# A change to a kernel

A Trainium2 kernel in raw Bass. Each change is traced through the code before it is run; then its result is given, and at the end why.

## The inputs

From the reference program:

~~~python
kernel_name = 'mk_xattn_ffn_d1_seqx_r4_555d32'
~~~

The reference program's inputs, by name, type and shape:

~~~text
x: float32 [4, 512, 512]
ctx_512: float32 [4, 512, 128]
L0_xattn_Wq: float32 [128, 128]
L0_xattn_Wk: float32 [128, 128]
L0_xattn_gamma_raw: float32 []
L0_ffn_gate_w: float32 [8, 512]
L0_ffn_w1: float32 [8, 352, 512]
L0_ffn_w2: float32 [8, 512, 352]
L0_ffn_w3: float32 [8, 352, 512]
L0_ffn_sw1: float32 [352, 512]
L0_ffn_sw2: float32 [512, 352]
L0_ffn_sw3: float32 [352, 512]
L0_ffn_expert_bias: float32 [8]
~~~

## The kernel

This version passes the check below. Parts that the changes do not touch are left out, as marked.

~~~python
from contextlib import ExitStack
import concourse.bass as bass
from concourse import mybir
ALU = mybir.AluOpType
ACT = mybir.ActivationFunctionType
AX = mybir.AxisListType
F32 = mybir.dt.float32
BF16 = mybir.dt.bfloat16
U32 = mybir.dt.uint32
I32 = mybir.dt.int32
P = 128
NB = 4
N = 512
D = 512
DC = 128
TOK = NB * N
TB = N // P
NT = NB * TB
DK = D // P
E = 8
HID = 352
HC = [(c, min(P, HID - c)) for c in range(0, HID, P)]
NH = len(HC)
TOPK_ATT = int(N * 0.3)
ROUNDS = (TOPK_ATT - 1) // 8
SIM_SCALE = 1.0 / (32.0 ** 0.5 * 4.0)
EPS = 1e-5
NEG = -3.0e38
GUESS = (0.35, 0.52, 0.70)
COUNTS = 3
AIM = float(TOPK_ATT - 4)
LEAST, MOST = float(TOPK_ATT - 8), float(TOPK_ATT - 1)
SLOTS = 2
REGION = TOK + P
U = 4
NR = -(-(TOK * SLOTS // P + E - 1) // U) * U
IDLE = NR - TOK * SLOTS // P
ROWS = E * REGION + IDLE * P
def xattn_moe_kernel(nc, x, ctxT, wqT, wkT, gamma, gate_wT, w1T, w3T, w2T, sw1T, sw3T, sw2T, bias, out):
    xs_dram = nc.dram_tensor("xs_sorted", (ROWS, D), BF16, kind="Internal").ap()
    ro_dram = nc.dram_tensor("routed_out", (NR * P, D), BF16, kind="Internal").ap()
    with ExitStack() as ctx:
        def sb(name, shape, dt=F32):
            return ctx.enter_context(nc.sbuf_tensor(name, shape, dt))
        def sem(name):
            return ctx.enter_context(nc.semaphore(name))
        bank = [ctx.enter_context(nc.psum_tensor(f"bank{i}", [P, 512], F32)) for i in range(8)]
# ... lines 48 to 53 left out
        ew1 = sb("ew1", [P, E, DK * HID], BF16)
        ew3 = sb("ew3", [P, E, DK * HID], BF16)
        ew2 = sb("ew2", [P, E, NH * D], BF16)
        xr = sb("xr", [P, NT, D])
        hT = sb("hT", [P, 2, N])
        qT = sb("qT", [P, N])
        kT = sb("kT", [P, N])
        S = sb("S", [P, 2, TB, N])
        A = sb("A", [P, TB, N])
        y = sb("y", [P, TB, D])
        yT = sb("yT", [P, 2, DK, N])
        work = sb("work", [P, 2, N])
        junk = sb("junk", [P, N], BF16)
        junka = sb("junka", [P, N], BF16)
        sil = sb("sil", [P, 2, N])
        hsh = sb("hsh", [P, NH, N])
        xs = sb("xs", [P, 2, SLOTS, D], BF16)
        zrow = sb("zrow", [P, D], BF16)
        ident = sb("ident", [P, P])
        identb = sb("identb", [P, P], BF16)
        before = sb("before", [P, P], BF16)
        onesb = sb("onesb", [P, P], BF16)
        iota8 = sb("iota8", [P, E])
        iotap = sb("iotap", [P, 1])
        ebase = sb("ebase", [P, E])
        tri8 = sb("tri8", [P, E, E])
        k128 = sb("k128", [P, TOK // P])
        tnum = sb("tnum", [1, NR])
        mhalf = sb("mhalf", [P, TB])
        gam = sb("gam", [P, 4])
# ... lines 84 to 93 left out
        nm2 = sb("nm2", [P, TB])
        m8 = sb("m8", [P, TB, 8])
        bns = sb("bns", [P, TB, 6])
        mvs = sb("mvs", [P, TB, 2])
        sds = sb("sds", [P, TB])
        half = sb("half", [P, TB])
        pt = sb("pt", [P, 3, 2, TB])
        ntg = sb("ntg", [P, 3, TB])
        sgn = sb("sgn", [P, 3, TB])
        over = sb("over", [P, 2, TB], U32)
        under = sb("under", [P, 2, TB], U32)
        den = sb("den", [P, TB])
        num = sb("num", [P, TB])
        dlt = sb("dlt", [P, TB])
        bad = sb("bad", [P, TB])
        badr = sb("badr", [P, 1])
        need = sb("need", [P, TB])
        pick = sb("pick", [P, TB, 8])
        thr = sb("thr", [P, TB])
        flag = sb("flag", [1, 1], I32)
        onef = sb("onef", [P, 1])
        s8 = sb("s8", [P, 8])
        biasb = sb("biasb", [P, E])
        sc = sb("sc", [P, TB, E])
        scb = sb("scb", [P, TB, E])
        top = sb("top", [P, TB, 8])
        topi = sb("topi", [P, TB, 8], U32)
        topf = sb("topf", [P, TB, SLOTS])
# ... lines 122 to 127 left out
        Mb = sb("Mb", [P, TB, E], BF16)
        pos = sb("pos", [P, TB, E])
        posf = sb("posf", [P, SLOTS, NT])
        posu = sb("posu", [P, NT, SLOTS], U32)
        carry = sb("carry", [P, E])
        padf = sb("padf", [P, E])
        padu = sb("padu", [P, E], U32)
        cnt = sb("cnt", [P, E])
        gt = sb("gt", [P, E, TOK // P])
        ntl = sb("ntl", [P, E])
        cumm = sb("cumm", [P, E, E])
        cum = sb("cum", [P, E])
        cmp = sb("cmp", [1, NR, E])
        cmn = sb("cmn", [1, NR, E])
        et = sb("et", [1, NR])
        cprev = sb("cprev", [1, NR])
        ete = sb("ete", [1, NR])
        rowf = sb("rowf", [1, NR])
        etab = sb("etab", [1, NR], I32)
        rowtab = sb("rowtab", [1, NR], I32)
        def bf(v, shape_from, **kw):
            return v.bitcast(BF16).rearrange(shape_from, **kw)
        xin = bf(S[:, 0, 0:2, :].rearrange("p a n -> p (a n)"), "p (u d) -> p u d", u=U)
        osb = bf(S[:, 0, 2:4, :].rearrange("p a n -> p (a n)"), "p (u d) -> p u d", u=U)
        gb = bf(S[:, 1, 0:2, :].rearrange("p a n -> p (a n)"), "p (u k d) -> p u k d", u=2, k=SLOTS)
        xT = bf(S[:, 1, 2, :], "p (u c t) -> p u c t", u=2, c=DK)
# ... lines 154 to 156 left out
        qkw_in = sem("qkw_in")
        ctx_in = [sem(f"ctx_in{b}") for b in range(NB)]
        x_in = [sem(f"x_in{b}") for b in range(NB)]
        small_in = sem("small_in")
        shared_in = sem("shared_in")
# ... lines 162 to 164 left out
        const_dve = sem("const_dve")
        gamma_sig = sem("gamma_sig")
        qk_mm = sem("qk_mm")
        qk_sb = sem("qk_sb")
        sim_mm = sem("sim_mm")
        sim_sb = sem("sim_sb")
        sig_done = sem("sig_done")
        masked = sem("masked")
        var_s = sem("var_s")
        std_s = sem("std_s")
        guesses = sem("guesses")
        signs = sem("signs")
        bad_done = sem("bad_done")
        flag_mm = sem("flag_mm")
        var1 = sem("var1")
        rstd1 = sem("rstd1")
        coef1 = sem("coef1")
        xln = sem("xln")
        v_done = sem("v_done")
        at_mm = sem("at_mm")
        x2_done = sem("x2_done")
        var2 = sem("var2")
        rstd2 = sem("rstd2")
        coef2 = sem("coef2")
        y_done = sem("y_done")
# ... lines 190 to 231 left out
        def _(sp):
            sp.dma_start(wq[:, :], wqT).then_inc(qkw_in, 16)
            sp.dma_start(wk[:, :], wkT).then_inc(qkw_in, 16)
            sp.dma_start(hT[:, 0, :], ctxT[:, 0:N]).then_inc(ctx_in[0], 16)
            sp.dma_start(xr[:, 0:TB, :], x_v[:, 0:TB, :]).then_inc(x_in[0], 16)
            sp.dma_start(gam[:, 0:1], gamma.to_broadcast([P, 1])).then_inc(small_in, 16)
            sp.dma_start(biasb[:, :], bias.to_broadcast([P, E])).then_inc(small_in, 16)
            sp.dma_start(gw[:, :, :], gate_wT).then_inc(small_in, 16)
            sp.dma_start(hT[:, 1, :], ctxT[:, N:2 * N]).then_inc(ctx_in[1], 16)
            sp.dma_start(xr[:, TB:2 * TB, :], x_v[:, TB:2 * TB, :]).then_inc(x_in[1], 16)
            sp.dma_start(sw1[:, :, :], sw1T).then_inc(shared_in, 16)
# ... lines 243 to 245 left out
            for b in range(2, NB):
                sp.wait_ge(qk_mm, 2 * (b - 1))
                sp.dma_start(hT[:, b % 2, :], ctxT[:, b * N:(b + 1) * N]).then_inc(ctx_in[b], 16)
                sp.dma_start(xr[:, b * TB:(b + 1) * TB, :], x_v[:, b * TB:(b + 1) * TB, :]).then_inc(x_in[b], 16)
            sp.wait_ge(tables, 1)
# ... lines 251 to 254 left out
            def load(t, u):
                row = sp.value_load(rowtab[0:1, bass.ds(t, 1)], min_val=0, max_val=ROWS - P)
                sp.dma_start(xin[:, u, :], xs_dram[bass.ds(row, P), :]).then_inc(xin_in[u], 16)
            for u in range(U):
                load(u, u)
            with sp.Fori(1, NR // U) as it:
                for u in range(U):
                    sp.wait_ge(rx_mm, it * U + (u + 1 - U))
                    load(it * U + u, u)
            for g in range(NT):
# ... lines 265 to 268 left out
        def _(pool):
# ... lines 270 to 276 left out
            g_.memset(half[:, :], 0.5).then_inc(consts, 1)
            g_.memset(onef[:, :], 1.0).then_inc(consts, 1)
            g_.iota(iota8[:, :], [[1, E]], base=0, channel_multiplier=0,
                    allow_small_or_imprecise_dtypes=True).then_inc(consts, 1)
            g_.iota(iotap[:, :], [[0, 1]], base=0, channel_multiplier=1,
                    allow_small_or_imprecise_dtypes=True).then_inc(consts, 1)
            g_.iota(ebase[:, :], [[REGION, E]], base=0, channel_multiplier=0,
                    allow_small_or_imprecise_dtypes=True).then_inc(consts, 1)
            g_.iota(k128[:, :], [[P, TOK // P]], base=0, channel_multiplier=0,
                    allow_small_or_imprecise_dtypes=True).then_inc(consts, 1)
            g_.iota(tnum[:, :], [[1, NR]], base=0, channel_multiplier=0,
                    allow_small_or_imprecise_dtypes=True).then_inc(consts, 1)
            pool.wait_ge(const_base, 3)
            g_.affine_select(out=ident[:, :], in_=ident[:, :], compare_op=ALU.not_equal, fill=1.0,
# ... lines 291 to 299 left out
            def deviation(b):
                pool.wait_ge(var_s, b + 1)
                g_.tensor_tensor(sds[:, :], mvs[:, :, 1], half[:, :], ALU.pow).then_inc(std_s, 1)
            def inverse1(b):
                pool.wait_ge(var1, b + 1)
                g_.tensor_tensor(rs[:, :], ve[:, :], mhalf[:, :], ALU.pow).then_inc(rstd1, 1)
            def inverse2(b):
                pool.wait_ge(var2, b + 1)
                g_.tensor_tensor(rs2[:, :], ve2[:, :], mhalf[:, :], ALU.pow).then_inc(rstd2, 1)
            def weights(e):
                pool.dma_start(ew1[:, e, :], w1T[e]).then_inc(experts_in, 16)
                pool.dma_start(ew3[:, e, :], w3T[e]).then_inc(experts_in, 16)
                for c, (h0, hn) in enumerate(HC):
                    pool.dma_start(ew2[0:hn, e, c * D:(c + 1) * D], w2T[e, h0:h0 + hn, :]).then_inc(experts_in, 16)
            deviation(0)
            inverse1(0)
            for b in range(NB):
# ... lines 317 to 323 left out
                for i in range(TB):
                    g = b * TB + i
                    for k in range(SLOTS):
                        pool.wait_ge(xs_done, g * SLOTS + k + 1)
                        g_.indirect_dma_start(
                            xs_dram, bass.IndirectOffsetOnAxis(posu[:, g, k:k + 1], 0),
                            xs[:, g % 2, k, :], None).then_inc(scat[g % 2 * SLOTS + k], 16)
            pool.wait_ge(pad_idx, 1)
            for e in range(E):
                g_.indirect_dma_start(xs_dram, bass.IndirectOffsetOnAxis(padu[:, e:e + 1], 0),
                                      zrow[:, :], None).then_inc(pad_out, 16)
            pool.wait_ge(tables, 1)
            with pool.Fori(0, NR // U) as it:
                for u in range(U):
                    pool.wait_ge(ro_sb, it * U + (u + 1))
                    pool.dma_start(ro_dram[bass.ds((it * U + u) * P, P), :], osb[:, u, :]).then_inc(ro_out[u], 16)
            for s in ro_out:
                pool.wait_ge(s, 16 * (NR // U))
            pool.wait_ge(out_rows, 1)
            for g in range(NT):
# ... lines 344 to 349 left out
        def _(act):
            def qk_copy(b):
                for j, (dst, n) in enumerate(((qT, 0), (kT, 1))):
                    act.wait_ge(qk_mm, 2 * b + j + 1)
                    nc.scalar.copy(dst[:, :], bank[n][:, :]).then_inc(qk_sb, 1)
            def sim_copy(b):
                for i in range(TB):
                    g = b * TB + i
                    act.wait_ge(sim_mm, g + 1)
                    if b >= 2:
                        act.wait_ge(masked, (b - 1) * TB)
                    nc.scalar.copy(S[:, b % 2, i, :], bank[i % 2][:, :]).then_inc(sim_sb, 1)
            def sigmoids(b):
                if b >= 1:
                    act.wait_ge(at_mm, b * TB)
                    act.wait_ge(v_done, b * TB)
                for i in range(TB):
                    act.wait_ge(sim_sb, b * TB + i + 1)
                    nc.scalar.activation(A[:, i, :], S[:, b % 2, i, :], ACT.Sigmoid, scale=SIM_SCALE).then_inc(sig_done, 1)
            def norm1(b):
                act.wait_ge(coef1, b + 1)
                for i in range(TB):
                    v = xr[:, b * TB + i, :]
                    nc.scalar.activation(v, v, ACT.Identity, bias=cfb[:, i:i + 1], scale=cfa[:, i:i + 1]).then_inc(xln, 1)
            def count_guesses(b):
                act.wait_ge(guesses, b + 1)
                for j in range(3):
                    for i in range(TB):
                        if b * 3 * TB + j * TB + i >= 1:
                            act.wait_ge(signs, b * 3 * TB + j * TB + i)
                        nc.scalar.activation(junka[:, :], S[:, b % 2, i, :], ACT.Sign, bias=ntg[:, j, i:i + 1],
                                             accum_out=sgn[:, j, i:i + 1]).then_inc(signs, 1)
            def norm2(b):
                act.wait_ge(coef2, b + 1)
                if b >= 1:
                    act.wait_ge(xs_done, b * TB * SLOTS)
                    act.wait_ge(yt_mm, b * TB)
                for i in range(TB):
                    nc.scalar.activation(y[:, i, :], xr[:, b * TB + i, :], ACT.Identity,
                                         bias=nm2[:, i:i + 1], scale=rs2[:, i:i + 1]).then_inc(y_done, 1)
            def yt_copy(b):
                if b >= 2:
                    act.wait_ge(u_mm, NH * (b - 1))
                for i in range(TB):
                    act.wait_ge(yt_mm, b * TB + i + 1)
                    nc.scalar.copy(yT[:, b % 2, :, i * P:(i + 1) * P],
                                   bank[2 + i % 2][:, :].rearrange("p (c t) -> p c t", c=DK)).then_inc(yt_sb, 1)
            def scores(b):
                act.wait_ge(logit_mm, b + 1)
                if b >= 1:
                    act.wait_ge(pos_done, b)
                nc.scalar.activation(sc[:, :, :], bank[7][:, 0:TB * E].rearrange("p (t e) -> p t e", e=E),
                                     ACT.Sigmoid).then_inc(score_done, 1)
            def scaled(b):
                act.wait_ge(gates, b + 1)
                for i in range(TB):
                    g = b * TB + i
                    for k in range(SLOTS):
                        if g >= 2:
                            act.wait_ge(scat[g % 2 * SLOTS + k], 16 * (g // 2))
                        nc.scalar.activation(xs[:, g % 2, k, :], y[:, i, :], ACT.Copy,
                                             scale=gate[:, k, i:i + 1]).then_inc(xs_done, 1)
            def silu_shared(b, c):
                n, hn = b * NH + c, HC[c][1]
                act.wait_ge(g_mm, n + 1)
                if n >= 2:
                    act.wait_ge(hsh_done, n - 1)
                nc.scalar.activation(sil[0:hn, n % 2, :], bank[4][0:hn, :], ACT.Silu).then_inc(sil_done, 1)
            act.wait_ge(small_in, 48)
            nc.scalar.activation(gam[:, 1:2], gam[:, 0:1], ACT.Sigmoid).then_inc(gamma_sig, 1)
            qk_copy(0)
            sim_copy(0)
            count_guesses(0)
            sigmoids(0)
            norm1(0)
            for b in range(NB):
                if b + 1 < NB:
                    qk_copy(b + 1)
                    sim_copy(b + 1)
                if b >= 1:
                    silu_shared(b - 1, 0)
                norm2(b)
                yt_copy(b)
                scores(b)
                if b >= 1:
                    silu_shared(b - 1, 1)
                if b + 1 < NB:
                    count_guesses(b + 1)
                else:
                    scaled(b)
                if b >= 1:
                    silu_shared(b - 1, 2)
                if b + 1 < NB:
                    scaled(b)
                    sigmoids(b + 1)
                    norm1(b + 1)
            for c in range(NH):
                silu_shared(NB - 1, c)
            def silu_routed(t, u):
                act.wait_ge(rg_mm, t + 1)
                nc.scalar.activation(rsil[:, u % 2, :], bank[u % 2][:, 0:HID], ACT.Silu).then_inc(rs_done, 1)
            def out_routed(t, u):
                act.wait_ge(ro_mm, t + 1)
                nc.scalar.copy(osb[:, u % U, :], bank[6][:, :]).then_inc(ro_sb, 1)
            def step(it, u, first=False, second=False):
                t, v = it * U + u, (u - 1) % U
                if not first or u >= 2:
                    act.wait_ge(rh_done, t - 1)
                silu_routed(t, u)
                if first and u == 0:
                    return
                if u == 0 and not second:
                    act.wait_ge(ro_out[v], it * 16 - 16)
                elif u >= 1 and not first:
                    act.wait_ge(ro_out[v], it * 16)
                out_routed(t - 1, v)
            for u in range(U):
                step(0, u, first=True)
            for u in range(U):
                step(1, u, second=True)
            with act.Fori(2, NR // U) as it:
                for u in range(U):
                    step(it, u)
            act.wait_ge(ro_out[U - 1], 16 * (NR // U - 1))
            out_routed(NR - 1, U - 1)
        @block.tensor
        def _(pe):
            def project(b):
                if b == 0:
                    pe.wait_ge(qkw_in, 32)
                pe.wait_ge(ctx_in[b], 16)
                for j, w in enumerate((wq, wk)):
                    if b >= 1:
                        pe.wait_ge(sim_sb, (b - 1) * TB + 3 + j)
                    nc.tensor.matmul(bank[j][:, :], w[:, :], hT[:, b % 2, :], start=True, stop=True).then_inc(qk_mm, 1)
            def similarity(b):
                pe.wait_ge(qk_sb, 2 * b + 2)
                for i in range(TB):
                    if i >= 2:
                        pe.wait_ge(sim_sb, b * TB + i - 1)
                    nc.tensor.matmul(bank[i % 2][:, :], qT[:, i * P:(i + 1) * P], kT[:, :],
                                     start=True, stop=True).then_inc(sim_mm, 1)
            def turn_a(b):
                pe.wait_ge(masked, (b + 1) * TB)
                for i in range(TB):
                    if i >= 2:
                        pe.wait_ge(x2_done, b * TB + i - 1)
                    elif b >= 1:
                        pe.wait_ge(yt_sb, (b - 1) * TB + 3 + i)
                    for j in range(TB):
                        mm = nc.tensor.transpose(bank[2 + i % 2][:, j * P:(j + 1) * P],
                                                 A[:, j, i * P:(i + 1) * P], ident[:, :])
                    mm.then_inc(at_mm, 1)
# ... lines 503 to 513 left out
            def logits(b):
                if b >= 1:
                    pe.wait_ge(pos_done, b)
                for i in range(TB):
                    pe.wait_ge(yt_sb, b * TB + i + 1)
                    for c in range(DK):
                        mm = nc.tensor.matmul(bank[7][:, i * E:(i + 1) * E], yT[:, b % 2, c, i * P:(i + 1) * P],
                                              gw[:, c, :], start=(c == 0), stop=(c == DK - 1))
                mm.then_inc(logit_mm, 1)
            def ranks(b):
                pe.wait_ge(sel_done, b + 1)
                o = TB * E
                for i in range(TB):
                    for j in range(i + 1):
                        nc.tensor.matmul(bank[7][:, o + i * E:o + (i + 1) * E], (before if j == i else onesb)[:, :],
                                         Mb[:, j, :], start=(j == 0), stop=(j == i))
                for j in range(TB):
                    mm = nc.tensor.matmul(bank[7][:, 2 * o:2 * o + E], onesb[:, :], Mb[:, j, :],
                                          start=(j == 0), stop=(j == TB - 1))
                mm.then_inc(rank_mm, 1)
            def shared_g(b, c):
                h0, hn = HC[c]
                n = b * NH + c
                if n == 0:
                    pe.wait_ge(shared_in, 16 * (2 + NH))
                if n >= 1:
                    pe.wait_ge(sil_done, n)
                if c == 0 and b >= 1:
                    pe.wait_ge(so_add, b * TB)
                for k in range(DK):
                    mm = nc.tensor.matmul(bank[4][0:hn, :], sw1[:, k, h0:h0 + hn], yT[:, b % 2, k, :],
                                          start=(k == 0), stop=(k == DK - 1))
                mm.then_inc(g_mm, 1)
            def shared_u(b, c):
                h0, hn = HC[c]
                n = b * NH + c
                if n >= 1:
                    pe.wait_ge(hsh_done, n)
                for k in range(DK):
                    mm = nc.tensor.matmul(bank[5][0:hn, :], sw3[:, k, h0:h0 + hn], yT[:, b % 2, k, :],
                                          start=(k == 0), stop=(k == DK - 1))
                mm.then_inc(u_mm, 1)
            def shared_out(b):
                pe.wait_ge(hsh_done, (b + 1) * NH)
                for i in range(TB):
                    if i >= 2:
                        pe.wait_ge(so_add, b * TB + i - 1)
                    for c, (h0, hn) in enumerate(HC):
                        mm = nc.tensor.matmul(bank[6 - 2 * (i % 2)][:, :], hsh[0:hn, c, i * P:(i + 1) * P],
                                              sw2[0:hn, c, :], start=(c == 0), stop=(c == NH - 1))
                    mm.then_inc(so_mm, 1)
            def flag_sum(b):
                pe.wait_ge(bad_done, b + 1)
                nc.tensor.matmul(bank[7][0:1, 2 * TB * E + E:2 * TB * E + E + 1], badr[:, :], onef[:, :],
                                 start=True, stop=True).then_inc(flag_mm, 1)
            project(0)
            pe.wait_ge(const_dve, 1)
            pe.wait_ge(consts, 12)
            similarity(0)
            flag_sum(0)
            for b in range(NB):
                if b + 1 < NB:
                    project(b + 1)
                    similarity(b + 1)
                turn_a(b)
                if b >= 1:
                    shared_g(b - 1, 0)
                    shared_u(b - 1, 0)
                turn_y(b)
                logits(b)
                if b >= 1:
                    shared_g(b - 1, 1)
                ranks(b)
                if b >= 1:
                    shared_u(b - 1, 1)
                    shared_g(b - 1, 2)
                    shared_u(b - 1, 2)
                    shared_out(b - 1)
                if b + 1 < NB:
                    flag_sum(b + 1)
            for c in range(NH):
                shared_g(NB - 1, c)
                shared_u(NB - 1, c)
            shared_out(NB - 1)
            def turn_x(t, u, turn):
                pe.wait_ge(xin_in[u], turn * 16 + 16)
                for c in range(DK):
                    mm = nc.tensor.transpose(bank[2 + u % 2][:, :].bitcast(BF16)[:, c * P:(c + 1) * P],
                                             xin[:, u, c * P:(c + 1) * P], identb[:, :])
                mm.then_inc(rx_mm, 1)
            def up(e, w, dst, u):
                for k in range(DK):
                    mm = nc.tensor.matmul(dst[:, 0:HID], xT[:, u % 2, k, :], w[:, e, k * HID:(k + 1) * HID],
                                          start=(k == 0), stop=(k == DK - 1))
                return mm
            def turn_h(u):
                for c in range(NH):
                    mm = nc.tensor.transpose(bank[7][:, :].bitcast(BF16)[:, c * P:(c + 1) * P],
                                             rh[:, u % 2, c * P:(c + 1) * P], identb[:, :])
                mm.then_inc(rt_mm, 1)
            def down(e):
                for c, (h0, hn) in enumerate(HC):
                    mm = nc.tensor.matmul(bank[6][:, :], rhT[0:hn, c, :], ew2[0:hn, e, c * D:(c + 1) * D],
                                          start=(c == 0), stop=(c == NH - 1))
                mm.then_inc(ro_mm, 1)
            def expert(t):
                return pe.value_load(etab[0:1, bass.ds(t, 1)], min_val=0, max_val=E - 1)
            def step(it, u, first=False, last=False):
                t = it * U + u
                if not last:
                    if not first or u >= 1:
                        pe.wait_ge(rx_sb, t)
                    turn_x(t + 1, (u + 1) % U, it + (u + 1) // U)
                e = expert(t)
                pe.wait_ge(rx_sb, t + 1)
                if not first or u >= 2:
                    pe.wait_ge(rs_done, t - 1)
                up(e, ew1, bank[u % 2], u).then_inc(rg_mm, 1)
                if not first or u >= 1:
                    pe.wait_ge(rh_done, t)
                    if not first or u >= 2:
                        pe.wait_ge(rt_sb, t - 1)
                    turn_h(u - 1)
                up(e, ew3, bank[4 + u % 2], u).then_inc(ru_mm, 1)
                if not first or u >= 1:
                    e1 = expert(t - 1)
                    pe.wait_ge(rt_sb, t)
                    if not first or u >= 2:
                        pe.wait_ge(ro_sb, t - 1)
                    down(e1)
            pe.wait_ge(tables, 1)
            pe.wait_ge(experts_in, 16 * E * (2 + NH))
            pe.wait_ge(const_dve, 2)
            pe.wait_ge(so_add, NT)
            turn_x(0, 0, 0)
            for u in range(U):
                step(0, u, first=True)
            with pe.Fori(1, NR // U - 1) as it:
                for u in range(U):
                    step(it, u)
            for u in range(U):
                step(NR // U - 1, u, last=(u == U - 1))
            t = NR
            pe.wait_ge(rh_done, t)
            pe.wait_ge(rt_sb, t - 1)
            turn_h(U - 1)
            e1 = expert(t - 1)
            pe.wait_ge(rt_sb, t)
            pe.wait_ge(ro_sb, t - 1)
            down(e1)
        @block.vector
        def _(dve):
            steps = [0]
            def mark(ins):
                steps[0] += 1
                return ins.then_inc(dve_step, 1)
            def settle():
                dve.wait_ge(dve_step, steps[0])
            v_ = nc.vector
            def stats1(b):
                dve.wait_ge(x_in[b], 16)
                if b >= 1:
                    dve.wait_ge(xln, b * TB)
                for i in range(TB):
                    mark(v_.bn_stats(bn[:, i, :], xr[:, b * TB + i, :]))
                settle()
                for i in range(TB):
                    mark(v_.bn_aggr(mv[:, i, :], bn[:, i, :]))
                settle()
                v_.tensor_scalar(ve[:, :], mv[:, :, 1], EPS, None, ALU.add).then_inc(var1, 1)
                dve.wait_ge(rstd1, b + 1)
                mark(v_.tensor_scalar(cfa[:, :], rs[:, :], gam[:, 2:3], None, ALU.mult))
                settle()
                mark(v_.scalar_tensor_tensor(cfb[:, :], cfa[:, :], -1.0, mv[:, :, 0], ALU.mult, ALU.mult))
                settle()
                v_.tensor_scalar(cfa[:, :], cfa[:, :], 1.0, None, ALU.add).then_inc(coef1, 1)
            def search_start(b):
                for i in range(TB):
                    dve.wait_ge(sim_sb, b * TB + i + 1)
                    mark(v_.bn_stats(bns[:, i, :], S[:, b % 2, i, :]))
                settle()
                for i in range(TB - 1):
                    mark(v_.bn_aggr(mvs[:, i, :], bns[:, i, :]))
                v_.bn_aggr(mvs[:, TB - 1, :], bns[:, TB - 1, :]).then_inc(var_s, 1)
                settle()
                dve.wait_ge(std_s, b + 1)
                for j, z in enumerate(GUESS):
                    mark(v_.scalar_tensor_tensor(pt[:, j, 0, :], sds[:, :], z, mvs[:, :, 0], ALU.mult, ALU.add))
                settle()
                v_.tensor_scalar(ntg[:, :, :], pt[:, :, 0, :], -1.0, None, ALU.mult).then_inc(guesses, 1)
            def narrow():
                mid = pt[:, 1, 1:2, :].to_broadcast([P, 2, TB])
                mark(v_.tensor_scalar(over[:, :, :], mid, AIM, None, ALU.is_gt))
                mark(v_.tensor_scalar(under[:, :, :], mid, AIM, None, ALU.is_le))
                settle()
                mark(v_.copy_predicated(pt[:, 0, :, :], over[:, :, :], pt[:, 1, :, :]))
                mark(v_.copy_predicated(pt[:, 2, :, :], under[:, :, :], pt[:, 1, :, :]))
                settle()
            def secant():
                mark(v_.tensor_tensor(den[:, :], pt[:, 0, 1, :], pt[:, 2, 1, :], ALU.subtract))
                mark(v_.tensor_tensor(dlt[:, :], pt[:, 2, 0, :], pt[:, 0, 0, :], ALU.subtract))
                settle()
                mark(v_.tensor_scalar(den[:, :], den[:, :], 1.0, None, ALU.max))
                settle()
                mark(v_.reciprocal(den[:, :], den[:, :]))
                mark(v_.scalar_tensor_tensor(num[:, :], pt[:, 0, 1, :], AIM, dlt[:, :], ALU.subtract, ALU.mult))
                settle()
                mark(v_.tensor_tensor(num[:, :], num[:, :], den[:, :], ALU.mult))
                settle()
                mark(v_.tensor_tensor(pt[:, 1, 0, :], num[:, :], pt[:, 0, 0, :], ALU.add))
                settle()
            def count(b):
                for i in range(TB):
                    mark(v_.tensor_scalar(junk[:, :], S[:, b % 2, i, :], pt[:, 1, 0, i:i + 1], None, ALU.is_ge,
                                          op1=ALU.add, accum_out=pt[:, 1, 1, i:i + 1]))
                    settle()
            def search_first(b):
                dve.wait_ge(signs, 3 * TB * (b + 1))
                mark(v_.tensor_scalar(pt[:, :, 1, :], sgn[:, :, :], 0.5, N / 2.0, ALU.mult, ALU.add))
                settle()
                narrow()
                secant()
            def search_step(b, last):
                count(b)
                narrow()
                if not last:
                    secant()
            def search_end(b):
                mark(v_.tensor_scalar(over[:, :, :], pt[:, 2, 1:2, :].to_broadcast([P, 2, TB]), LEAST, None, ALU.is_lt))
                settle()
                mark(v_.copy_predicated(pt[:, 2, :, :], over[:, :, :], pt[:, 0, :, :]))
                settle()
                mark(v_.tensor_scalar(bad[:, :], pt[:, 2, 1, :], MOST, None, ALU.is_gt))
                mark(v_.tensor_scalar(need[:, :], pt[:, 2, 1, :], -1.0, MOST, ALU.mult, ALU.add))
                settle()
                mark(v_.scalar_tensor_tensor(bad[:, :], pt[:, 2, 1, :], LEAST, bad[:, :], ALU.is_lt, ALU.add))
                settle()
                v_.tensor_reduce(badr[:, :], bad[:, :], AX.X, ALU.add).then_inc(bad_done, 1)
                dve.wait_ge(bad_done, b + 1)
            def window(b, i):
                w = work[:, i % 2, :]
                src = S[:, b % 2, i, :]
                mark(v_.tensor_scalar(w, src, pt[:, 2, 0, i:i + 1], NEG, ALU.is_ge, ALU.mult))
                settle()
                mark(v_.tensor_tensor(w, w, src, ALU.add))
                settle()
                mark(v_.max(m8[:, i, :], w))
                settle()
            def threshold():
                mark(v_.tensor_tensor(pick[:, :, :], iota8[:, :].rearrange("p (t e) -> p t e", t=1).to_broadcast([P, TB, E]),
                                      need[:, :].rearrange("p (t e) -> p t e", e=1).to_broadcast([P, TB, E]), ALU.is_equal))
                settle()
                mark(v_.tensor_tensor(pick[:, :, :], pick[:, :, :], m8[:, :, :], ALU.mult))
                settle()
                mark(v_.tensor_reduce(thr[:, :], pick[:, :, :], AX.X, ALU.add))
                settle()
            def threshold_by_rounds(b):
                dve.wait_ge(flag_mm, b + 1)
                mark(v_.tensor_copy(flag[:, :], bank[7][0:1, 2 * TB * E + E:2 * TB * E + E + 1]))
                settle()
                left = dve.value_load(flag[0:1, 0:1], min_val=0, max_val=P * TB)
                w = work[:, 0, :]
                with dve.If(left > 0):
                    with dve.Fori(0, TB) as i:
                        dve.drain()
                        v_.tensor_copy(w, S[:, b % 2, :, :].rearrange("p t n -> p (t n)")[:, bass.ds(i * N, N)])
                        dve.drain()
                        with dve.Fori(0, ROUNDS) as _:
                            v_.max(s8[:, :], w)
                            dve.drain()
                            v_.match_replace(w, s8[:, :], w, NEG)
                            dve.drain()
                        v_.max(s8[:, :], w)
                        dve.drain()
                        q = (TOPK_ATT - 1) % 8
                        v_.tensor_copy(thr[:, bass.ds(i, 1)], s8[:, q:q + 1])
                        dve.drain()
                with dve.Else():
                    dve.nop()
            def mask(b):
                for i in range(TB):
                    dve.wait_ge(sig_done, b * TB + i + 1)
                    v_.scalar_tensor_tensor(A[:, i, :], S[:, b % 2, i, :], thr[:, i:i + 1], A[:, i, :],
                                            ALU.is_ge, ALU.mult).then_inc(masked, 1)
            def residual(b):
                for i in range(TB):
                    g = b * TB + i
                    dve.wait_ge(masked, g + 1)
                    dve.wait_ge(xln, g + 1)
                    v_.scalar_tensor_tensor(xr[:, g, :], A[:, i, :], gam[:, 3:4], xr[:, g, :],
                                            ALU.mult, ALU.add).then_inc(v_done, 1)
                for i in range(TB):
                    g = b * TB + i
                    dve.wait_ge(at_mm, g + 1)
                    dve.wait_ge(v_done, g + 1)
                    v_.scalar_tensor_tensor(xr[:, g, :], bank[2 + i % 2][:, :], gam[:, 3:4], xr[:, g, :],
                                            ALU.mult, ALU.add).then_inc(x2_done, 1)
                for i in range(TB):
                    dve.wait_ge(x2_done, b * TB + i + 1)
                    mark(v_.bn_stats(bn2[:, i, :], xr[:, b * TB + i, :]))
                settle()
                for i in range(TB):
                    mark(v_.bn_aggr(mv2[:, i, :], bn2[:, i, :]))
                settle()
                v_.tensor_scalar(ve2[:, :], mv2[:, :, 1], EPS, None, ALU.add).then_inc(var2, 1)
            def coefficients2(b):
                dve.wait_ge(rstd2, b + 1)
                v_.scalar_tensor_tensor(nm2[:, :], rs2[:, :], -1.0, mv2[:, :, 0], ALU.mult, ALU.mult).then_inc(coef2, 1)
            def route(b):
                dve.wait_ge(score_done, b + 1)
                bc = biasb[:, :].rearrange("p (t e) -> p t e", t=1).to_broadcast([P, TB, E])
                mark(v_.tensor_tensor(scb[:, :, :], sc[:, :, :], bc, ALU.add))
                settle()
                for i in range(TB):
                    mark(v_.max(top[:, i, :], scb[:, i, :]))
                settle()
                for i in range(TB):
                    mark(v_.max_index(topi[:, i, :], top[:, i, :], scb[:, i, :]))
                settle()
                mark(v_.tensor_copy(topf[:, :, :], topi[:, :, 0:SLOTS]))
                settle()
                io = iota8[:, :].rearrange("p (t e) -> p t e", t=1).to_broadcast([P, TB, E])
                for k in range(SLOTS):
                    mark(v_.tensor_tensor(oh[:, k, b * TB:(b + 1) * TB, :], io, topf[:, :, k:k + 1].to_broadcast([P, TB, E]), ALU.is_equal))
                settle()
                if b >= 1:
                    dve.wait_ge(xs_done, b * TB * SLOTS)
                v_.tensor_tensor(Mb[:, :, :], oh[:, 0, b * TB:(b + 1) * TB, :], oh[:, 1, b * TB:(b + 1) * TB, :], ALU.add).then_inc(sel_done, 1)
                for k in range(SLOTS):
                    mark(v_.tensor_tensor(tmp8[:, k, :, :], oh[:, k, b * TB:(b + 1) * TB, :], sc[:, :, :], ALU.mult))
                settle()
                v_.tensor_reduce(gate[:, :, :].rearrange("p k t -> p (k t)"),
                                 tmp8[:, :, :, :].rearrange("p k t e -> p (k t) e"), AX.X, ALU.add).then_inc(gates, 1)
            def place(b):
                dve.wait_ge(rank_mm, b + 1)
# ... lines 849 to 860 left out
            def mult_shared(b, c):
                n, hn = b * NH + c, HC[c][1]
                dve.wait_ge(sil_done, n + 1)
                dve.wait_ge(u_mm, n + 1)
                if b >= 1:
                    dve.wait_ge(so_mm, b * TB)
                v_.tensor_tensor(hsh[0:hn, c, :], sil[0:hn, n % 2, :], bank[5][0:hn, :], ALU.mult).then_inc(hsh_done, 1)
            def add_shared(b, tiles=range(TB)):
                for i in tiles:
                    g = b * TB + i
                    dve.wait_ge(so_mm, g + 1)
                    v_.tensor_tensor(xr[:, g, :], xr[:, g, :], bank[6 - 2 * (i % 2)][:, :], ALU.add).then_inc(so_add, 1)
            def make_tables():
# ... lines 874 to 877 left out
                KT = TOK // P
# ... lines 879 to 905 left out
            def output_rows():
# ... lines 907 to 910 left out
                mark(v_.tensor_tensor(oh[:, :, :, :].rearrange("p k t e -> p (k t) e"),
                                      oh[:, :, :, :].rearrange("p k t e -> p (k t) e"),
                                      shift[:, :].rearrange("p (t e) -> p t e", t=1).to_broadcast([P, SLOTS * NT, E]), ALU.mult))
                settle()
                mark(v_.tensor_reduce(outf[:, :, :], oh[:, :, :, :], AX.X, ALU.add))
                settle()
                mark(v_.tensor_tensor(outf[:, :, :], outf[:, :, :], posf[:, :, :], ALU.add))
                settle()
                v_.tensor_copy(outu[:, :, :], outf[:, :, :]).then_inc(out_rows, 1)
            dve.wait_ge(gamma_sig, 1)
            mark(v_.tensor_scalar(gam[:, 2:3], gam[:, 1:2], -1.0, 1.0, ALU.mult, ALU.add))
            mark(v_.tensor_scalar(gam[:, 3:4], gam[:, 1:2], 0.5, None, ALU.mult))
            dve.wait_ge(consts, 12)
            mark(v_.tensor_copy(carry[:, :], ebase[:, :]))
            v_.tensor_copy(identb[:, :], ident[:, :]).then_inc(const_dve, 1)
            settle()
            search_start(0)
            stats1(0)
            for b in range(NB):
                search_first(b)
                search_step(b, False)
                if b >= 2:
                    mult_shared(b - 2, 2)
                search_step(b, False)
                search_step(b, True)
                search_end(b)
                for i in range(TB):
                    window(b, i)
                    if b >= 2:
                        add_shared(b - 2, [i])
                threshold()
                threshold_by_rounds(b)
                mask(b)
                residual(b)
                if b + 1 < NB:
                    search_start(b + 1)
                coefficients2(b)
                if b + 1 < NB:
                    stats1(b + 1)
                if b >= 1:
                    mult_shared(b - 1, 0)
                route(b)
                place(b)
                if b >= 1:
                    mult_shared(b - 1, 1)
            mult_shared(NB - 2, 2)
            add_shared(NB - 2)
            make_tables()
            output_rows()
            for c in range(NH):
                mult_shared(NB - 1, c)
            add_shared(NB - 1)
            def out_x(t, u):
                dve.wait_ge(rx_mm, t + 1)
                v_.tensor_copy(xT[:, u % 2, :, :].rearrange("p c t -> p (c t)"),
                               bank[2 + u % 2][:, :].bitcast(BF16)[:, 0:DK * P]).then_inc(rx_sb, 1)
            def out_h(t):
                dve.wait_ge(rt_mm, t + 1)
                v_.tensor_copy(rhT[:, :, :].rearrange("p c t -> p (c t)"),
                               bank[7][:, :].bitcast(BF16)[:, 0:NH * P]).then_inc(rt_sb, 1)
            def mult(t, u):
                dve.wait_ge(rs_done, t + 1)
                dve.wait_ge(ru_mm, t + 1)
                v_.tensor_tensor(rh[:, u % 2, 0:HID], rsil[:, u % 2, :], bank[4 + u % 2][:, 0:HID], ALU.mult).then_inc(rh_done, 1)
            def step(it, u, first=False, last=False):
                t = it * U + u
                if not last:
                    if not first or u >= 1:
                        dve.wait_ge(ru_mm, t)
                    out_x(t + 1, u + 1)
                if not first or u >= 1:
                    if not first or u >= 2:
                        dve.wait_ge(ro_mm, t - 1)
                    out_h(t - 1)
                if not first or u >= 2:
                    dve.wait_ge(rt_mm, t - 1)
                mult(t, u)
# ... lines 988 to 996 left out
            for u in range(U):
                step(NR // U - 1, u, last=(u == U - 1))
            dve.wait_ge(ro_mm, NR - 1)
            out_h(NR - 1)
            for g in range(NT):
# ... lines 1002 to 1005 left out
def kernel(x, ctx_512, L0_xattn_Wq, L0_xattn_Wk, L0_xattn_gamma_raw, L0_ffn_gate_w, L0_ffn_w1, L0_ffn_w2, L0_ffn_w3,
# ... lines 1007 to 1010 left out
    def up(w):
        return np.ascontiguousarray(np.asarray(w).T.reshape(DK, P, -1).transpose(1, 0, 2))
# ... lines 1013 to 1028 left out
    args = [nc.dram_tensor(name, a.shape, mybir.dt.from_np(a.dtype), kind="ExternalInput").ap()
            for name, a in arrays.items()]
    out = nc.dram_tensor("out", (TOK, D), F32, kind="ExternalOutput").ap()
# ... lines 1032 to 1035 left out
~~~

## The check

Each version is built for the chip and then run in the instruction-level simulator with its race detector on. The run must end, and the outputs must be finite and agree with the reference within bounds. A version can fail by a data race, a semaphore race, a deadlock, NaN or inf, wrong values, a read of memory that it has not written, or a refusal by the build. The simulator fills memory that was never written with NaN and refuses most reads of bytes that still belong to an earlier tile.

## Change 1, to the kernel above

~~~diff
--- before.py
+++ after.py
@@ -63,7 +63,7 @@
         y = sb("y", [P, TB, D])
         yT = sb("yT", [P, 2, DK, N])
         work = sb("work", [P, 2, N])
-        junk = sb("junk", [P, N], BF16)
+        junk = sb("junk", [P, TB, N], BF16)
         junka = sb("junka", [P, N], BF16)
         sil = sb("sil", [P, 2, N])
         hsh = sb("hsh", [P, NH, N])
@@ -105,8 +105,7 @@
         den = sb("den", [P, TB])
         num = sb("num", [P, TB])
         dlt = sb("dlt", [P, TB])
-        bad = sb("bad", [P, TB])
-        badr = sb("badr", [P, 1])
+        found = sb("found", [P, 1])
         need = sb("need", [P, TB])
         pick = sb("pick", [P, TB, 8])
         thr = sb("thr", [P, TB])
@@ -137,8 +136,8 @@
         ntl = sb("ntl", [P, E])
         cumm = sb("cumm", [P, E, E])
         cum = sb("cum", [P, E])
-        cmp = sb("cmp", [1, NR, E])
-        cmn = sb("cmn", [1, NR, E])
+        cmp = hT[0:1, 0, 0:NR * E].rearrange("p (t e) -> p t e", e=E)
+        cmn = hT[0:1, 1, 0:NR * E].rearrange("p (t e) -> p t e", e=E)
         et = sb("et", [1, NR])
         cprev = sb("cprev", [1, NR])
         ete = sb("ete", [1, NR])
@@ -174,7 +173,7 @@
         std_s = sem("std_s")
         guesses = sem("guesses")
         signs = sem("signs")
-        bad_done = sem("bad_done")
+        found_done = sem("found_done")
         flag_mm = sem("flag_mm")
         var1 = sem("var1")
         rstd1 = sem("rstd1")
@@ -422,10 +421,11 @@
             count_guesses(0)
             sigmoids(0)
             norm1(0)
+            qk_copy(1)
+            sim_copy(1)
             for b in range(NB):
                 if b + 1 < NB:
-                    qk_copy(b + 1)
-                    sim_copy(b + 1)
+                    count_guesses(b + 1)
                 if b >= 1:
                     silu_shared(b - 1, 0)
                 norm2(b)
@@ -433,14 +433,13 @@
                 scores(b)
                 if b >= 1:
                     silu_shared(b - 1, 1)
+                if b + 2 < NB:
+                    qk_copy(b + 2)
+                    sim_copy(b + 2)
+                if b >= 1:
+                    silu_shared(b - 1, 2)
+                scaled(b)
                 if b + 1 < NB:
-                    count_guesses(b + 1)
-                else:
-                    scaled(b)
-                if b >= 1:
-                    silu_shared(b - 1, 2)
-                if b + 1 < NB:
-                    scaled(b)
                     sigmoids(b + 1)
                     norm1(b + 1)
             for c in range(NH):
@@ -563,18 +562,17 @@
                                               sw2[0:hn, c, :], start=(c == 0), stop=(c == NH - 1))
                     mm.then_inc(so_mm, 1)
             def flag_sum(b):
-                pe.wait_ge(bad_done, b + 1)
-                nc.tensor.matmul(bank[7][0:1, 2 * TB * E + E:2 * TB * E + E + 1], badr[:, :], onef[:, :],
+                pe.wait_ge(found_done, b + 1)
+                nc.tensor.matmul(bank[7][0:1, 2 * TB * E + E:2 * TB * E + E + 1], found[:, :], onef[:, :],
                                  start=True, stop=True).then_inc(flag_mm, 1)
             project(0)
             pe.wait_ge(const_dve, 1)
             pe.wait_ge(consts, 12)
             similarity(0)
+            project(1)
+            similarity(1)
             flag_sum(0)
             for b in range(NB):
-                if b + 1 < NB:
-                    project(b + 1)
-                    similarity(b + 1)
                 turn_a(b)
                 if b >= 1:
                     shared_g(b - 1, 0)
@@ -584,6 +582,9 @@
                 if b >= 1:
                     shared_g(b - 1, 1)
                 ranks(b)
+                if b + 2 < NB:
+                    project(b + 2)
+                    similarity(b + 2)
                 if b >= 1:
                     shared_u(b - 1, 1)
                     shared_g(b - 1, 2)
@@ -618,17 +619,17 @@
                 mm.then_inc(ro_mm, 1)
             def expert(t):
                 return pe.value_load(etab[0:1, bass.ds(t, 1)], min_val=0, max_val=E - 1)
-            def step(it, u, first=False, last=False):
+            def step(it, u, e1, e, first=False, last=False):
                 t = it * U + u
                 if not last:
                     if not first or u >= 1:
                         pe.wait_ge(rx_sb, t)
                     turn_x(t + 1, (u + 1) % U, it + (u + 1) // U)
-                e = expert(t)
                 pe.wait_ge(rx_sb, t + 1)
                 if not first or u >= 2:
                     pe.wait_ge(rs_done, t - 1)
                 up(e, ew1, bank[u % 2], u).then_inc(rg_mm, 1)
+                e2 = expert(t + 1) if u + 1 < U else None
                 if not first or u >= 1:
                     pe.wait_ge(rh_done, t)
                     if not first or u >= 2:
@@ -636,28 +637,29 @@
                     turn_h(u - 1)
                 up(e, ew3, bank[4 + u % 2], u).then_inc(ru_mm, 1)
                 if not first or u >= 1:
-                    e1 = expert(t - 1)
                     pe.wait_ge(rt_sb, t)
                     if not first or u >= 2:
                         pe.wait_ge(ro_sb, t - 1)
                     down(e1)
+                return e2
+            def turn(it, first=False, last=False):
+                e1, e = None if first else expert(it * U - 1), expert(it * U)
+                for u in range(U):
+                    e1, e = e, step(it, u, e1, e, first=first, last=last and u == U - 1)
+                return e1
             pe.wait_ge(tables, 1)
             pe.wait_ge(experts_in, 16 * E * (2 + NH))
             pe.wait_ge(const_dve, 2)
             pe.wait_ge(so_add, NT)
             turn_x(0, 0, 0)
-            for u in range(U):
-                step(0, u, first=True)
+            turn(0, first=True)
             with pe.Fori(1, NR // U - 1) as it:
-                for u in range(U):
-                    step(it, u)
-            for u in range(U):
-                step(NR // U - 1, u, last=(u == U - 1))
+                turn(it)
+            e1 = turn(NR // U - 1, last=True)
             t = NR
             pe.wait_ge(rh_done, t)
             pe.wait_ge(rt_sb, t - 1)
             turn_h(U - 1)
-            e1 = expert(t - 1)
             pe.wait_ge(rt_sb, t)
             pe.wait_ge(ro_sb, t - 1)
             down(e1)
@@ -724,9 +726,9 @@
                 settle()
             def count(b):
                 for i in range(TB):
-                    mark(v_.tensor_scalar(junk[:, :], S[:, b % 2, i, :], pt[:, 1, 0, i:i + 1], None, ALU.is_ge,
+                    mark(v_.tensor_scalar(junk[:, i, :], S[:, b % 2, i, :], pt[:, 1, 0, i:i + 1], None, ALU.is_ge,
                                           op1=ALU.add, accum_out=pt[:, 1, 1, i:i + 1]))
-                    settle()
+                settle()
             def search_first(b):
                 dve.wait_ge(signs, 3 * TB * (b + 1))
                 mark(v_.tensor_scalar(pt[:, :, 1, :], sgn[:, :, :], 0.5, N / 2.0, ALU.mult, ALU.add))
@@ -743,26 +745,24 @@
                 settle()
                 mark(v_.copy_predicated(pt[:, 2, :, :], over[:, :, :], pt[:, 0, :, :]))
                 settle()
-                mark(v_.tensor_scalar(bad[:, :], pt[:, 2, 1, :], MOST, None, ALU.is_gt))
                 mark(v_.tensor_scalar(need[:, :], pt[:, 2, 1, :], -1.0, MOST, ALU.mult, ALU.add))
                 settle()
-                mark(v_.scalar_tensor_tensor(bad[:, :], pt[:, 2, 1, :], LEAST, bad[:, :], ALU.is_lt, ALU.add))
-                settle()
-                v_.tensor_reduce(badr[:, :], bad[:, :], AX.X, ALU.add).then_inc(bad_done, 1)
-                dve.wait_ge(bad_done, b + 1)
-            def window(b, i):
-                w = work[:, i % 2, :]
-                src = S[:, b % 2, i, :]
-                mark(v_.tensor_scalar(w, src, pt[:, 2, 0, i:i + 1], NEG, ALU.is_ge, ALU.mult))
-                settle()
-                mark(v_.tensor_tensor(w, w, src, ALU.add))
-                settle()
-                mark(v_.max(m8[:, i, :], w))
-                settle()
-            def threshold():
                 mark(v_.tensor_tensor(pick[:, :, :], iota8[:, :].rearrange("p (t e) -> p t e", t=1).to_broadcast([P, TB, E]),
                                       need[:, :].rearrange("p (t e) -> p t e", e=1).to_broadcast([P, TB, E]), ALU.is_equal))
                 settle()
+                v_.tensor_reduce(found[:, :], pick[:, :, :].rearrange("p t e -> p (t e)"), AX.X, ALU.add).then_inc(found_done, 1)
+            def windows(b, pair):
+                for i in pair:
+                    mark(v_.tensor_scalar(work[:, i % 2, :], S[:, b % 2, i, :], pt[:, 2, 0, i:i + 1], NEG, ALU.is_ge, ALU.mult))
+                settle()
+                for i in pair:
+                    mark(v_.tensor_tensor(work[:, i % 2, :], work[:, i % 2, :], S[:, b % 2, i, :], ALU.add))
+                settle()
+                for i in pair:
+                    mark(v_.max(m8[:, i, :], work[:, i % 2, :]))
+                settle()
+            def threshold(b):
+                dve.wait_ge(found_done, b + 1)
                 mark(v_.tensor_tensor(pick[:, :, :], pick[:, :, :], m8[:, :, :], ALU.mult))
                 settle()
                 mark(v_.tensor_reduce(thr[:, :], pick[:, :, :], AX.X, ALU.add))
@@ -771,9 +771,9 @@
                 dve.wait_ge(flag_mm, b + 1)
                 mark(v_.tensor_copy(flag[:, :], bank[7][0:1, 2 * TB * E + E:2 * TB * E + E + 1]))
                 settle()
-                left = dve.value_load(flag[0:1, 0:1], min_val=0, max_val=P * TB)
+                done = dve.value_load(flag[0:1, 0:1], min_val=0, max_val=P * TB)
                 w = work[:, 0, :]
-                with dve.If(left > 0):
+                with dve.If(done < P * TB):
                     with dve.Fori(0, TB) as i:
                         dve.drain()
                         v_.tensor_copy(w, S[:, b % 2, :, :].rearrange("p t n -> p (t n)")[:, bass.ds(i * N, N)])
@@ -934,19 +934,19 @@
                 search_step(b, False)
                 search_step(b, True)
                 search_end(b)
-                for i in range(TB):
-                    window(b, i)
+                for pair in ((0, 1), (2, 3)):
+                    windows(b, pair)
                     if b >= 2:
-                        add_shared(b - 2, [i])
-                threshold()
+                        add_shared(b - 2, pair)
+                threshold(b)
                 threshold_by_rounds(b)
                 mask(b)
                 residual(b)
-                if b + 1 < NB:
-                    search_start(b + 1)
                 coefficients2(b)
                 if b + 1 < NB:
                     stats1(b + 1)
+                if b + 1 < NB:
+                    search_start(b + 1)
                 if b >= 1:
                     mult_shared(b - 1, 0)
                 route(b)
~~~

### Trace

1. The hunks, in order.
 - `junk` grows to [P, TB, N] BF16.
 - `bad` and `badr` go, and `found` [P,1] comes.
 - `cmp` and `cmn` become views of `hT[0:1, 0/1, 0:NR*E]`.
 - Semaphore `bad_done` becomes `found_done`.
 - ACT: `qk_copy(1)`, `sim_copy(1)` move ahead of the loop, later ones become `b + 2`, and `count_guesses(b + 1)` moves to the loop head.
 - PE: `flag_sum` reads `found`; `project`/`similarity` run one batch further ahead (banks 0, 1).
 - PE routed part: `expert` values are carried between steps by `turn`.
 - DVE: `count` settles once; `search_end` makes `pick` and `found`; `windows` works in pairs; `threshold(b)` waits on `found_done`; the `If` tests `done < P * TB`.
 - DVE loop: `search_start(b + 1)` moves behind `coefficients2(b)` and `stats1(b + 1)`.
 - No hunk touches the Pool block.

2. Space. `junk` goes from 1024 to 4096 bytes per partition, +3072. NR is 32+7=39 rounded up to 40, so `cmp` and `cmn` give back 2 × 40·8·4 = 2560. `bad` gives back 16, and `found` replaces `badr` at equal size. Net growth is 496 bytes; the whole total cannot be formed because declarations are left out.

3. Do the `hT` views fit, and who still reads those bytes? 320 fp32 elements fit in a 512-element row. The last readers of `hT` halves 0 and 1 are `project(2)` and `project(3)`. DVE reaches `make_tables` after `search_start(3)`, which waits `sim_sb` ≥ 13 to 16. Those increments follow `sim_mm`, which follows `qk_sb`, which follows `qk_mm` of batch 3. The chain orders the reads before the reuse. The body of `make_tables` is partly left out; its ops on the views are not judged.

4. `count`: are four unsettled ops independent? They write `junk[:, 0..3, :]` and `pt[:, 1, 1, 0..3]`, and read `pt[:, 1, 0, i]` and S. No op reads another's output, and `settle()` after the loop comes before `narrow()`. Closed.

5. `found`: with LEAST=145 and MOST=152, a valid count gives `need` 0 to 7, exactly one hit in `iota8` (0 to 7). A half-integer count or one out of range gives none. Summing over P=128 partitions and TB=4 gives 512 when all rows are found; below that the rounds run. `pick` is read by the reduce whose completion raises `found_done`, and `threshold(b)` waits `found_done >= b + 1` before it overwrites `pick`. PE reads `found` after the same wait, and the next write of `found` comes after DVE has waited `flag_mm >= b + 1`. The sense of the branch is the right one.

6. `windows`: pair (0,1) uses `work` halves 0 and 1, with a settle after every stage; pair (2,3) starts after the settle behind the `max` ops. No overlap.

7. Start-up order on PE and ACT. PE: `project(1)` waits `sim_sb` ≥ 3 and 4, which `sim_copy(0)` supplies. `similarity(1)` waits `qk_sb` ≥ 4, supplied by `qk_copy(1)`, which stands behind `norm1(0)` on ACT. `norm1(0)` waits `coef1` ≥ 1, from `stats1(0)`. At the start DVE runs `search_start(0)` then `stats1(0)`, and Pool runs `deviation(0)` then `inverse1(0)`: the orders agree. `flag_sum(0)` follows `similarity(1)`, so DVE gets `flag_mm` = 1 and goes on to `mask(0)` and `residual(0)`.

8. ACT at loop head b=0: `count_guesses(1)` waits `guesses` ≥ 2, incremented at the end of `search_start(1)`. DVE reaches that after `residual(0)`, `coefficients2(0)`, `stats1(1)`. Do any of these need ACT work queued behind `count_guesses(1)`? `residual(0)` needs `xln` ≥ 4 from `norm1(0)`, already issued, and `at_mm` from PE `turn_a(0)`, which waits `masked` ≥ 4 only. `coefficients2(0)` needs `rstd2` ≥ 1 from Pool. `stats1(1)` needs `xln` ≥ 4 and Pool's `rstd1` ≥ 2. No ACT cycle here, so the question passes to Pool.

9. Pool order. `deviation(b)` waits `var_s` ≥ b+1 and gives `std_s`; `inverse1(b)` waits `var1` ≥ b+1 and gives `rstd1`. Both sit on Pool's one in-order stream. The calls for batch 1 fall in left-out lines, but the printed passing code fixes their relative order. There, `search_start(1)` ran first: it raised `var_s` to 2 and then blocked on `dve.wait_ge(std_s, b + 1)` = 2, before `stats1(1)` could raise `var1` to 2. Had Pool held `inverse1(1)` first, Pool would have waited for `var1` ≥ 2 while DVE waited for `std_s` ≥ 2, and that version could not end. So Pool runs `deviation(1)` before `inverse1(1)`.

10. The same stream against the new DVE order. After `coefficients2(0)`, `stats1(1)` raises `var1` to 2 and stops at `dve.wait_ge(rstd1, b + 1)`, value 2. `rstd1` stands at 1. Its second increment is `inverse1(1)`, behind `deviation(1)`. `deviation(1)` stands at `pool.wait_ge(var_s, b + 1)`, value 2, while `var_s` is 1. The only source of the second `var_s` increment is the last `bn_aggr` in `search_start(1)`, which DVE now issues after `stats1(1)`. DVE waits for Pool and Pool waits for DVE.

11. Could an earlier stop come instead? If `deviation(1)` also precedes `inverse2(0)` in the hidden lines, DVE stops one wait sooner, at `dve.wait_ge(rstd2, b + 1)` in `coefficients2(0)`. Either placement gives the same kind of cycle. Nothing else writes `rstd1` or `var_s` in the printed code, and no wait depends on timing here.

12. Remaining places. `sim_copy(b + 2)` waits `masked` ≥ (b+1)·TB, given by `mask(b)`, so S half b%2 is free. In the routed part, `turn` hands step u the values expert(t-1) and expert(t); for u=3 `e2` is None and the next turn reloads both, and the last turn returns expert(NR-1). The values agree with the old ones. `turn_y` and `place` are partly left out and untouched.

13. Ranking. Before the stop in batch 0 the printed accesses show no unordered pair and no illegal operand. The cycle of step 10 holds on every schedule, in the first trip of the loop. The forecast is a hang: DVE waiting in `stats1(1)` (or `coefficients2(0)`), Pool in `deviation(1)`, with ACT waiting on `guesses` ≥ 2 behind them.

Verdict before the run: it deadlocks (chance of passing: 4 in 100).

### Result

The version deadlocked.

~~~text
DeadlockException: Deadlock detected!
simulate(): machine quiescent with 18 timeline(s) still parked — deadlock:
  core 0 I-1198: parked on SemWait { wait: SyncWait { sync_type: semaphore, id: 138, ant_name: Some("y_done"), wait_mode: sem_ge_imm, wait_value: Some(1), wait_reg: None }, receive_overhead_ns: 12 }
  core 0 I-305: parked on SemWait { wait: SyncWait { sync_type: semaphore, id: 122, ant_name: Some("var_s"), wait_mode: sem_ge_imm, wait_value: Some(2), wait_reg: None }, receive_overhead_ns: 35 }
  core 0 I-3068: parked on SemWait { wait: SyncWait { sync_type: semaphore, id: 129, ant_name: Some("rstd1"), wait_mode: sem_ge_imm, wait_value: Some(2), wait_reg: None }, receive_overhead_ns: 7 }
[cut]
~~~

## Trying a fix

Step 10 found it: I-305 is Pool's `deviation(1)` at `var_s` 2, I-3068 is DVE's `stats1(1)` at `rstd1` 2. DVE therefore passed `rstd2` 1, so `inverse2(0)` precedes `deviation(1)`; only `search_start` against `stats1` needs swapping. Most parked waits are cut.

~~~diff
--- before.py
+++ after.py
@@ -945,7 +945,6 @@
                 coefficients2(b)
                 if b + 1 < NB:
+                    search_start(b + 1)
                     stats1(b + 1)
-                if b + 1 < NB:
-                    search_start(b + 1)
                 if b >= 1:
                     mult_shared(b - 1, 0)
~~~

With `coefficients2(b)` still first, DVE now asks for `rstd2`, `std_s`, `rstd1` in the order in which Pool serves them. `search_start(b + 1)` needs only `sim_sb`, already raised by the earlier `sim_copy`, and its `guesses` releases ACT. No space or count changes. Later batches were never reached: the aliased `cmp`, `cmn` and the carried `expert` values could hide a fault, though the printed waits order them. Chance of passing: 86 in 100.

The patched version passed the check.

The run confirms that the swap ends the deadlock and that the kernel agrees with the reference; the patched version was not run on a chip. The patch cures the fault. It gives up one detail, `search_start` behind `stats1`; `coefficients2(b)` still comes first. The forecast's "needs only `sim_sb`" is false: `search_start` also waits `std_s`, which Pool's `deviation` raises. Pool's calls for batch 1 are in left-out lines, so the order that the try gives for them is inferred from the waits and the message.

## Why change 1 failed

The rule that decides the case comes from the code: when one engine waits for the answer to one request before it raises the next, an in-order helper must serve the two in that order. Before the change `search_start` stood ahead of `stats1` on DVE, which kept Pool's order. A chip would hang too, because each wait holds back its engine's later instructions. The Trainium skill's page on debugging hangs names an unsatisfiable set of semaphore waits as a usual cause.

The trace in hindsight. The verdict was right, by the real cause. Steps 9 and 10 decided it.

Step 8 is false in "which waits `masked` ≥ 4 only": `turn_a(0)` also waits `x2_done` ≥ 1 and ≥ 2 for `i` = 2 and 3. `residual(0)` supplies these, so its conclusion stands.

Step 11 left open where `inverse2(0)` sits in the left-out Pool lines; the message settled it, as the try says. Steps 3 and 12 left `make_tables`, `turn_y` and `place` unjudged; the patched version passed with them as they are.

To carry over. When a change swaps two blocks on one engine that each hand work to another engine and wait for the answer, check that the helper's in-order stream serves them in the new order; if its lines are hidden, derive its order from the waits of the passing version, as far as they fix it.
